# A change to a kernel

A Trainium2 kernel in Tile for eight cores. Each change is traced through the code before it is run; then its result is given, and at the end why.

## The inputs

From the reference program:

~~~python
kernel_name = 'mk_adj_ffn_d2_adj_r2_a02c66'
~~~

The reference program's inputs, by name, type and shape, before any split over the cores:

~~~text
x: bfloat16 [128, 64, 128]
adj: bfloat16 [128, 64, 64]
L0_gnn_W: bfloat16 [128, 128]
L0_gnn_a: bfloat16 [256, 1]
L0_ffn_Wr: bfloat16 [128, 8]
L0_ffn_W1s: bfloat16 [128, 512]
L0_ffn_b1s: bfloat16 [512]
L0_ffn_W2s: bfloat16 [512, 128]
L0_ffn_b2s: bfloat16 [128]
L0_ffn_W1p: bfloat16 [8, 128, 512]
L0_ffn_b1p: bfloat16 [8, 512]
L0_ffn_W2p: bfloat16 [8, 512, 128]
L0_ffn_b2p: bfloat16 [8, 128]
L1_gnn_W_t: bfloat16 [128, 128]
L1_gnn_b_t: bfloat16 [128]
L1_gnn_W_h: bfloat16 [128, 128]
L1_gnn_theta: bfloat16 [128, 128]
L1_ffn_Wg: bfloat16 [128, 8]
L1_ffn_bg: bfloat16 [8]
L1_ffn_W1: bfloat16 [8, 128, 256]
L1_ffn_b1: bfloat16 [8, 256]
L1_ffn_W2: bfloat16 [8, 256, 128]
L1_ffn_b2: bfloat16 [8, 128]
~~~

## The kernel

This version passes the check below.

~~~python
from contextlib import ExitStack
from concourse import mybir
from concourse.masks import make_identity
BF = mybir.dt.bfloat16
F32 = mybir.dt.float32
ACT = mybir.ActivationFunctionType
ALU = mybir.AluOpType
AX = mybir.AxisListType
D = 128
GR = [(0, 2), (2, 3), (5, 3)]
TIE = 2.0 ** -20
def input_shard_spec():
    ax = ("core_a", "core_b", "hbm")
    return {"x": (ax, None, None), "adj": (ax, None, None)}
def kernel(tc, ins, outs):
    nc = tc.nc
    out = outs[0]
    with ExitStack() as es:
        cp = es.enter_context(tc.sbuf_pool(name="const", bufs=1))
        hp = es.enter_context(tc.sbuf_pool(name="hid", bufs=3))
        pu = es.enter_context(tc.psum_pool(name="pu", bufs=2))
        pd = es.enter_context(tc.psum_pool(name="pd", bufs=2))
        pm = es.enter_context(tc.psum_pool(name="pm", bufs=2))
        def cst(shape, dt, name):
            return cp.tile(shape, dt, name=name)
        def pmt(shape, dt):
            return pm.tile(shape, dt, name="mm")
        x_v = ins["x"].rearrange("(k b) t d -> (b t) k d", b=2)
        adj_v = ins["adj"].rearrange("(k b) i j -> (b i) k j", b=2)
        x_sb = cst([128, 8, D], BF, "x")
        adj_sb = cst([128, 8, 64], BF, "adj")
        W_sb = cst([128, D], BF, "W0")
        a_sb = cst([128, 2], BF, "a0")
        Wr_sb = cst([128, 8], BF, "Wr")
        b1raw = cst([52, 128], BF, "b1raw")
        b2cat = cst([9, D], BF, "b2cat")
        W1 = cst([128, 9, 512], BF, "W1")
        W2 = cst([128, 9, 4, D], BF, "W2")
        G3 = cst([128, 3, D], BF, "G3")
        bt = cst([1, D], BF, "bt")
        Wg_sb = cst([128, 8], BF, "Wg")
        bg = cst([1, 8], BF, "bg")
        b2r = cst([8, D], BF, "b2r")
        V1 = cst([128, 8, 256], BF, "V1")
        V2 = cst([128, 8, 2, D], BF, "V2")
        def ldx(g):
            k0, n = GR[g]
            nc.sync.dma_start(x_sb[:, k0:k0 + n, :], x_v[:, k0:k0 + n, :])
        ldx(0)
        nc.scalar.dma_start(adj_sb[:], adj_v)
        nc.sync.dma_start(W_sb[:], ins["L0_gnn_W"][:, :])
        nc.sync.dma_start(a_sb[:], ins["L0_gnn_a"].rearrange("(c f) o -> f (c o)", c=2))
        ldx(1)
        ldx(2)
        nc.sync.dma_start(b1raw[0:4, :], ins["L0_ffn_b1s"].rearrange("(c f) -> c f", c=4))
        nc.sync.dma_start(b1raw[4:36, :], ins["L0_ffn_b1p"].rearrange("e (c f) -> (e c) f", c=4))
        nc.sync.dma_start(b1raw[36:52, :], ins["L1_ffn_b1"].rearrange("e (c f) -> (e c) f", c=2))
        nc.sync.dma_start(Wr_sb[:], ins["L0_ffn_Wr"][:, :])
        nc.sync.dma_start(W1[:, 0, :], ins["L0_ffn_W1s"][:, :])
        nc.sync.dma_start(W2[:, 0, :, :], ins["L0_ffn_W2s"].rearrange("(c f) d -> f c d", c=4))
        nc.sync.dma_start(b2cat[0:8, :], ins["L0_ffn_b2p"][:, :])
        nc.sync.dma_start(b2cat[8:9, :], ins["L0_ffn_b2s"].rearrange("(o d) -> o d", o=1))
        for e in range(8):
            nc.sync.dma_start(W1[:, 1 + e, :], ins["L0_ffn_W1p"][e, :, :])
            nc.sync.dma_start(W2[:, 1 + e, :, :], ins["L0_ffn_W2p"][e, :, :].rearrange("(c f) d -> f c d", c=4))
        nc.sync.dma_start(G3[:, 0, :], ins["L1_gnn_theta"][:, :])
        nc.sync.dma_start(G3[:, 1, :], ins["L1_gnn_W_t"][:, :])
        nc.sync.dma_start(G3[:, 2, :], ins["L1_gnn_W_h"][:, :])
        nc.sync.dma_start(bt[:], ins["L1_gnn_b_t"].rearrange("(o d) -> o d", o=1))
        nc.sync.dma_start(Wg_sb[:], ins["L1_ffn_Wg"][:, :])
        nc.sync.dma_start(bg[:], ins["L1_ffn_bg"].rearrange("(o d) -> o d", o=1))
        nc.sync.dma_start(b2r[:], ins["L1_ffn_b2"][:, :])
        nc.sync.dma_start(V1[:], ins["L1_ffn_W1"].rearrange("e d f -> d e f"))
        nc.sync.dma_start(V2[:], ins["L1_ffn_W2"].rearrange("e (c f) d -> f e c d", c=2))
        nc.scalar.preload_act_table_set("natural_log_exp_and_others")
        ident = cst([128, 128], BF, "ident")
        make_identity(nc, ident[:])
        eps6 = cst([128, 1], F32, "eps6")
        nc.vector.memset(eps6[:], 1e-6)
        eps5 = cst([128, 1], F32, "eps5")
        nc.vector.memset(eps5[:], 1e-5)
        mhalf = cst([128, 8], F32, "mhalf")
        nc.vector.memset(mhalf[:], -0.5)
        ones1 = cst([1, 128], BF, "ones1")
        nc.vector.memset(ones1[:], 1.0)
        P_bd = cst([128, 8, 128], BF, "Pbd")
        nc.gpsimd.memset(P_bd[:], 0.0)
        A_bd = cst([128, 8, 128], BF, "Abd")
        nc.gpsimd.memset(A_bd[:], 0.0)
        tie = cst([128, 8], F32, "tie")
        nc.gpsimd.iota(tie[:], pattern=[[1, 8]], base=0, channel_multiplier=0, allow_small_or_imprecise_dtypes=True)
        nc.gpsimd.tensor_scalar(tie[:], tie[:], -TIE, None, op0=ALU.mult)
        mT = [cst([9, 8, 128], BF, f"mT{i}") for i in range(2)]
        nc.gpsimd.memset(mT[0][:], 1.0)
        WT_ps = pmt([128, 128], BF)
        nc.tensor.transpose(WT_ps[:], W_sb[:], ident[:])
        WT = cst([128, 128], BF, "WT")
        nc.vector.tensor_copy(WT[:], WT_ps[:])
        wa_ps = pmt([128, 2], F32)
        nc.tensor.matmul(wa_ps[:], lhsT=WT[:], rhs=a_sb[:], start=True, stop=True)
        wa = cst([128, 2, 64], BF, "wa")
        nc.vector.tensor_copy(wa[:], wa_ps[:].unsqueeze(2).to_broadcast([128, 2, 64]))
        ladj = cst([128, 8, 64], F32, "ladj")
        xn = {}
        xT = {}
        for i in "abcd":
            xn[i] = cst([128, 8, D], BF, f"xn{i}")
            xT[i] = cst([128, 8, 128], BF, f"xT{i}")
        stt = cst([128, 4, 8, 6], F32, "stats")
        mvt = cst([128, 4, 8, 2], F32, "mv")
        rst = cst([128, 4, 8], F32, "rstd")
        x1 = cst([128, 8, D], F32, "x1")
        x2 = cst([128, 8, D], F32, "x2")
        x2m = cst([128, 8, D], F32, "x2m")
        x3 = cst([128, 8, D], F32, "x3")
        x4 = cst([128, 8, D], F32, "x4")
        yo = cst([128, 8, D], BF, "yo")
        def layernorm(g, src, l, fast=False):
            k0, n = GR[g]
            s = slice(k0, k0 + n)
            li = "abcd".index(l)
            for k in range(k0, k0 + n):
                nc.vector.bn_stats(stt[:, li, k, :], src[:, k, :])
            for k in range(k0, k0 + n):
                nc.vector.bn_aggr(mvt[:, li, k, :], stt[:, li, k, :])
            rs = rst[:, li, s]
            if fast:
                nc.scalar.activation(rs, mvt[:, li, s, 1], ACT.Ln, bias=eps5[:])
                nc.scalar.activation(rs, rs, ACT.Exp, scale=-0.5)
            else:
                nc.vector.tensor_scalar(rs, mvt[:, li, s, 1], 1e-5, None, op0=ALU.add)
                nc.gpsimd.tensor_tensor(rs, rs, mhalf[:, 0:n], op=ALU.pow)
            for k in range(k0, k0 + n):
                eng = nc.vector if (fast and k % 2 == 0) else nc.gpsimd
                eng.tensor_scalar(xn[l][:, k, :], src[:, k, :], mvt[:, li, k, 0:1], rst[:, li, k:k + 1],
                                  op0=ALU.subtract, op1=ALU.mult)
            ps = pmt([128, n, 128], BF)
            for k in range(n):
                nc.tensor.transpose(ps[:, k, :], xn[l][:, k0 + k, :], ident[:])
            nc.vector.tensor_copy(xT[l][:, s, :], ps[:])
        e_t = cst([128, 8, 64], F32, "e")
        rl = cst([128, 8, 64], F32, "rl")
        mx = cst([128, 8], F32, "mx")
        sm = cst([128, 8], F32, "sm")
        wh = cst([128, 8, D], BF, "wh")
        pt = cst([128, 8, 128], BF, "pt")
        def gnn0(g):
            k0, n = GR[g]
            s = slice(k0, k0 + n)
            nc.scalar.activation(ladj[:, s, :], adj_sb[:, s, :], ACT.Ln, bias=eps6[:], scale=1.0)
            layernorm(g, x_sb, "a", fast=True)
            xt = xT["a"]
            z = pmt([128, n, 64], F32)
            nc.tensor.matmul(z[0:64, :, :], lhsT=wa[:, 1, :], rhs=xt[:, s, 0:64], start=True, stop=False, skip_group_check=True)
            nc.tensor.matmul(z[64:128, :, :], lhsT=wa[:, 1, :], rhs=xt[:, s, 64:128], start=True, stop=False, skip_group_check=True)
            for k in range(n):
                nc.tensor.matmul(z[:, k, :], lhsT=xt[:, k0 + k, :], rhs=wa[:, 0, :], start=False, stop=(k == n - 1), skip_group_check=True)
            wh_ps = pd.tile([128, n, D], F32, name="dn")
            for k in range(n):
                nc.tensor.matmul(wh_ps[:, k, :], lhsT=xt[:, k0 + k, :], rhs=W_sb[:], start=True, stop=True)
            e = e_t[:, s, :]
            nc.scalar.activation(rl[:, s, :], z[:], ACT.Relu, scale=0.8)
            nc.vector.scalar_tensor_tensor(e, z[:], 0.2, ladj[:, s, :], op0=ALU.mult, op1=ALU.add)
            nc.vector.tensor_tensor(e, e, rl[:, s, :], op=ALU.add)
            nc.vector.tensor_reduce(mx[:, s], e, axis=AX.X, op=ALU.max)
            nc.vector.tensor_tensor(e, e, mx[:, s].unsqueeze(2).to_broadcast([128, n, 64]), op=ALU.subtract)
            for b in range(2):
                q = slice(64 * b, 64 * b + 64)
                nc.scalar.activation(P_bd[q, s, q], e_t[q, s, :], ACT.Exp)
            nc.scalar.copy(wh[:, s, :], wh_ps[:])
            pt_ps = pmt([128, n, 128], BF)
            for k in range(n):
                nc.tensor.transpose(pt_ps[:, k, :], P_bd[:, k0 + k, :], ident[:])
            nc.vector.tensor_copy(pt[:, s, :], pt_ps[:])
            nc.vector.tensor_reduce(sm[:, s], P_bd[:, s, :], axis=AX.X, op=ALU.add)
            nc.vector.reciprocal(sm[:, s], sm[:, s])
            o_ps = pu.tile([128, n, D], F32, name="up")
            for k in range(n):
                nc.tensor.matmul(o_ps[:, k, :], lhsT=pt[:, k0 + k, :], rhs=wh[:, k0 + k, :], start=True, stop=True)
            for k in range(n):
                nc.vector.scalar_tensor_tensor(x1[:, k0 + k, :], o_ps[:, k, :], sm[:, k0 + k:k0 + k + 1], x_sb[:, k0 + k, :], op0=ALU.mult, op1=ALU.add)
        AT = cst([128, 8, 128], BF, "AT")
        def adjnorm():
            nrm = cst([128, 8], F32, "nrm")
            nc.vector.tensor_reduce(nrm[:], adj_sb[:], axis=AX.X, op=ALU.add)
            nc.vector.tensor_scalar(nrm[:], nrm[:], 1e-6, None, op0=ALU.add)
            nc.gpsimd.tensor_tensor(nrm[:], nrm[:], mhalf[:], op=ALU.pow)
            for k in range(8):
                for b in range(2):
                    q = slice(b * 64, b * 64 + 64)
                    nc.gpsimd.tensor_scalar(A_bd[q, k, q], adj_sb[q, k, :], nrm[q, k:k + 1], None, op0=ALU.mult)
            for h in range(2):
                ps = pmt([128, 4, 128], BF)
                for k in range(4):
                    nc.tensor.transpose(ps[:, k, :], A_bd[:, h * 4 + k, :], ident[:])
                nc.vector.tensor_tensor(AT[:, h * 4:h * 4 + 4, :], ps[:],
                                        nrm[:, h * 4:h * 4 + 4].unsqueeze(2).to_broadcast([128, 4, 128]), op=ALU.mult)
        lg = [cst([128, 8, 8], F32, f"lg{i}") for i in range(2)]
        m8 = [cst([128, 8, 8], F32, f"m8{i}") for i in range(2)]
        mk = [cst([128, 8, 8], F32, f"mk{i}") for i in range(2)]
        mkb = [cst([128, 8, 8], BF, f"mkb{i}") for i in range(2)]
        cc_t = cst([128, 8], F32, "cc")
        dd_t = cst([128, 8, 8], F32, "dd")
        def router(g, i, xt, Wsb, bias):
            k0, n = GR[g]
            s = slice(k0, k0 + n)
            ps = pmt([128, n, 8], F32)
            for k in range(n):
                nc.tensor.matmul(ps[:, k, :], lhsT=xt[:, k0 + k, :], rhs=Wsb[:], start=True, stop=True)
            l = lg[i][:, s, :]
            nc.vector.tensor_tensor(l, ps[:], bias[:].unsqueeze(1).to_broadcast([128, n, 8]), op=ALU.add)
            for k in range(k0, k0 + n):
                nc.vector.max(m8[i][:, k, :], lg[i][:, k, :])
            m = mk[i][:, s, :]
            m2 = m8[i][:, s, 1:2].to_broadcast([128, n, 8])
            nc.vector.tensor_tensor(m, l, m2, op=ALU.is_ge)
            if i == 0:
                nc.vector.tensor_tensor(cc_t[:, s], m8[i][:, s, 0], m8[i][:, s, 1], op=ALU.add)
                d = dd_t[:, s, :]
                nc.vector.scalar_tensor_tensor(d, cc_t[:, s].unsqueeze(2).to_broadcast([128, n, 8]), -0.5, l, op0=ALU.mult, op1=ALU.add)
                nc.scalar.activation(d, d, ACT.Tanh)
                nc.vector.tensor_scalar(d, d, 0.5, 0.5, op0=ALU.mult, op1=ALU.add)
                nc.vector.tensor_tensor(m, m, d, op=ALU.mult)
            nc.gpsimd.tensor_copy(mkb[i][:, s, :], m)
            t_ps = pmt([8, n, 128], BF)
            for k in range(n):
                nc.tensor.transpose(t_ps[:, k, :], mkb[i][:, k0 + k, :], ident[:])
            nc.vector.tensor_copy(mT[i][0:8, s, :], t_ps[:])
        def expert(gs, xt, w1, w2, b1col, nch, extra=None):
            k0 = GR[gs[0]][0]
            n = sum(GR[g][1] for g in gs)
            T = n * 128
            hT = hp.tile([128, nch, 640], BF, name=f"hT{nch}")
            xf = xt[:, k0:k0 + n, :].rearrange("p k t -> p (k t)")
            for c in range(nch):
                up = pu.tile([128, 640], F32, name="up")
                for t0 in range(0, T, 512):
                    t1 = min(T, t0 + 512)
                    nc.tensor.matmul(up[:, t0:t1], lhsT=w1[:, c * 128:(c + 1) * 128], rhs=xf[:, t0:t1], start=True, stop=True)
                nc.scalar.activation(hT[:, c, 0:T], up[:, 0:T], ACT.Gelu, bias=b1T[:, b1col + c:b1col + c + 1], scale=1.0)
            res = []
            for g in gs:
                g0, gn = GR[g]
                dn = pd.tile([128, gn, D], F32, name="dn")
                for k in range(gn):
                    kk = g0 - k0 + k
                    for c in range(nch):
                        nc.tensor.matmul(dn[:, k, :], lhsT=hT[:, c, kk * 128:(kk + 1) * 128], rhs=w2[:, c, :],
                                         start=(c == 0), stop=(c == nch - 1 and extra is None))
                    if extra is not None:
                        nc.tensor.matmul(dn[:, k, :], lhsT=extra[0][:, g0 + k, :], rhs=extra[1][:], start=False, stop=True)
                res.append((g, dn))
            return res
        def l0_step(gs, e):
            if e < 0:
                for g, dn in expert(gs, xT["b"], W1[:, 0, :], W2[:, 0, :, :], 0, 4, extra=(mT[0], b2cat)):
                    k0, n = GR[g]
                    nc.vector.tensor_tensor(x2[:, k0:k0 + n, :], dn[:], x1[:, k0:k0 + n, :], op=ALU.add)
                return
            for g, dn in expert(gs, xT["b"], W1[:, 1 + e, :], W2[:, 1 + e, :, :], 4 + 4 * e, 4):
                k0, n = GR[g]
                for k in range(n):
                    kk = k0 + k
                    nc.vector.scalar_tensor_tensor(x2[:, kk, :], dn[:, k, :], mk[0][:, kk, e:e + 1], x2[:, kk, :], op0=ALU.mult, op1=ALU.add)
        def l1_step(gs, e):
            for g, dn in expert(gs, xT["d"], V1[:, e, :], V2[:, e, :, :], 36 + 2 * e, 2):
                k0, n = GR[g]
                for k in range(n):
                    kk = k0 + k
                    dst = yo if e == 7 else x4
                    nc.vector.scalar_tensor_tensor(dst[:, kk, :], dn[:, k, :], mk[1][:, kk, e:e + 1], x4[:, kk, :], op0=ALU.mult, op1=ALU.add)
        f_t = cst([128, 8, D], BF, "f")
        th_t = cst([128, 8, D], F32, "th")
        o_t = cst([128, 8, D], F32, "o")
        mn_t = cst([128, 8, D], F32, "mn")
        pre_t = cst([128, 8, D], F32, "pre")
        def gnn1(g):
            k0, n = GR[g]
            s = slice(k0, k0 + n)
            nc.gpsimd.tensor_scalar(x2m[:, s, :], x2[:, s, :], -2.0, None, op0=ALU.add)
            layernorm(g, x2, "c")
            xt = xT["c"]
            f_ps = pmt([128, n, D], F32)
            for k in range(n):
                nc.tensor.matmul(f_ps[:, k, :], lhsT=xt[:, k0 + k, :], rhs=G3[:, 0, :], start=True, stop=True)
            nc.vector.tensor_copy(f_t[:, s, :], f_ps[:])
            t_ps = pmt([128, n, D], F32)
            for k in range(n):
                nc.tensor.matmul(t_ps[:, k, :], lhsT=xt[:, k0 + k, :], rhs=G3[:, 1, :], start=True, stop=False)
                nc.tensor.matmul(t_ps[:, k, :], lhsT=ones1[:], rhs=bt[:], start=False, stop=True)
            th = th_t[:, s, :]
            nc.scalar.activation(th, t_ps[:], ACT.Tanh, scale=0.5)
            d_ps = pmt([128, n, D], F32)
            for k in range(n):
                nc.tensor.matmul(d_ps[:, k, :], lhsT=AT[:, k0 + k, :], rhs=f_t[:, k0 + k, :], start=True, stop=False)
                nc.tensor.matmul(d_ps[:, k, :], lhsT=xt[:, k0 + k, :], rhs=nWh[:], start=False, stop=True)
            h_ps = pmt([128, n, D], F32)
            for k in range(n):
                nc.tensor.matmul(h_ps[:, k, :], lhsT=xt[:, k0 + k, :], rhs=G3[:, 2, :], start=True, stop=True)
            o = o_t[:, s, :]
            mn = mn_t[:, s, :]
            nc.vector.scalar_tensor_tensor(th, th, 1.0, d_ps[:], op0=ALU.add, op1=ALU.mult)
            nc.vector.scalar_tensor_tensor(o, th, 0.5, h_ps[:], op0=ALU.mult, op1=ALU.add)
            nc.vector.tensor_scalar(mn, o, 0.0, 0.5, op0=ALU.min, op1=ALU.mult)
            nc.scalar.activation(mn, mn, ACT.Tanh, scale=-1.0)
            nc.vector.scalar_tensor_tensor(pre_t[:, s, :], o, 0.0, x2m[:, s, :], op0=ALU.max, op1=ALU.add)
            nc.vector.tensor_scalar(mn, mn, 1.0, None, op0=ALU.add)
            nc.vector.reciprocal(mn, mn)
            nc.vector.scalar_tensor_tensor(x3[:, s, :], mn, 2.0, pre_t[:, s, :], op0=ALU.mult, op1=ALU.add)
        def pre1(g):
            k0, n = GR[g]
            s = slice(k0, k0 + n)
            layernorm(g, x3, "d")
            router(g, 1, xT["d"], Wg_sb, bgt)
            y_ps = pmt([128, n, D], F32)
            for k in range(n):
                nc.tensor.matmul(y_ps[:, k, :], lhsT=mT[1][0:8, k0 + k, :], rhs=b2r[:], start=True, stop=True)
            nc.vector.tensor_tensor(x4[:, s, :], y_ps[:], x3[:, s, :], op=ALU.add)
        out_v = out.rearrange("(r k b) t d -> (b t) r k d", r=8, b=2)
        def exchange(i, k0, n):
            every = cst([128, 8, n, D], BF, f"every{i}")
            ev = every[:].rearrange("p r k d -> p r (k d)")
            with tc.collective(replica_groups=[list(range(8))], shared_outs=[ev], sems=1) as cc:
                (recv,) = cc.sems
                inc = cc.remote_dma_broadcast_einops(ev, yo[:, k0:k0 + n, :].rearrange("p k d -> p (k d)"), remote_sem=recv, repeat="R p f -> S p R f")
                cc.wait_inc(recv, inc, acquire=[ev])
            for r in range(8):
                nc.sync.dma_start(out_v[:, r, k0:k0 + n, :], every[:, r, :, :])
        gnn0(0)
        layernorm(0, x1, "b")
        gnn0(1)
        b1T_ps = pmt([128, 52], BF)
        nc.tensor.transpose(b1T_ps[:], b1raw[:], ident[0:52, 0:52])
        b1T = cst([128, 52], F32, "b1T")
        nc.vector.tensor_copy(b1T[:], b1T_ps[:])
        gnn0(2)
        router(0, 0, xT["b"], Wr_sb, tie)
        l0_step([0], -1)
        layernorm(1, x1, "b")
        router(1, 0, xT["b"], Wr_sb, tie)
        l0_step([0], 0)
        l0_step([1], -1)
        l0_step([1], 0)
        layernorm(2, x1, "b")
        router(2, 0, xT["b"], Wr_sb, tie)
        nWh = cst([128, D], BF, "nWh")
        nc.gpsimd.tensor_scalar(nWh[:], G3[:, 2, :], -1.0, None, op0=ALU.mult)
        bg_ps = pmt([128, 8], F32)
        nc.tensor.matmul(bg_ps[:], lhsT=ones1[:], rhs=bg[:], start=True, stop=True)
        bgt = cst([128, 8], F32, "bgt")
        nc.vector.tensor_tensor(bgt[:], bg_ps[:], tie[:], op=ALU.add)
        adjnorm()
        for e in range(1, 8):
            l0_step([0, 1], e)
        gnn1(0)
        gnn1(1)
        pre1(0)
        pre1(1)
        for e in range(-1, 8):
            l0_step([2], e)
        gnn1(2)
        pre1(2)
        for e in range(8):
            l1_step([0, 1], e)
        exchange(0, 0, 5)
        for e in range(8):
            l1_step([2], e)
        exchange(1, 5, 3)
~~~

## The check

Each version is built for the chip and then run in the instruction-level simulator with its race detector on. The run must end, and the outputs must be finite and agree with the reference within bounds. A version can fail by a data race, a semaphore race, a deadlock, NaN or inf, wrong values, a read of memory that it has not written, or a refusal by the build. The simulator fills memory that was never written with NaN and refuses most reads of bytes that still belong to an earlier tile. Tile gives a tile its slot at its first write; tiles of one tag take their slots in the order in which the code first writes them, while other ready work may be reordered; a deadlock over slots is found when the kernel is built.

## Change 1, to the kernel above

~~~diff
--- before.py
+++ after.py
@@ -6,29 +6,62 @@
 ACT = mybir.ActivationFunctionType
 ALU = mybir.AluOpType
 AX = mybir.AxisListType
+ENG = mybir.EngineType
 D = 128
-GR = [(0, 2), (2, 3), (5, 3)]
+GR = [(0, 2), (2, 4), (6, 2)]
 TIE = 2.0 ** -20
 def input_shard_spec():
     ax = ("core_a", "core_b", "hbm")
     return {"x": (ax, None, None), "adj": (ax, None, None)}
+class Weaver:
+    def __init__(self):
+        self.flags = {}
+        self.now = 0.0
+    def set(self, flag, lat=0.0):
+        self.flags[flag] = self.now + lat
+    def run(self, streams):
+        st = [[t, i, g, None] for i, (t, g) in enumerate(streams)]
+        while st:
+            ready = []
+            for s in st:
+                if s[3] is None:
+                    ready.append((s[0], s[1], s))
+                elif s[3] in self.flags:
+                    ready.append((max(s[0], self.flags[s[3]]), s[1], s))
+            assert ready, [s[3] for s in st]
+            t, _, s = min(ready, key=lambda r: r[:2])
+            self.now = max(self.now, t)
+            s[3] = None
+            try:
+                y = next(s[2])
+            except StopIteration:
+                st.remove(s)
+                continue
+            if isinstance(y, str):
+                s[0], s[3] = t, y
+            else:
+                s[0] = t + y
 def kernel(tc, ins, outs):
     nc = tc.nc
     out = outs[0]
     with ExitStack() as es:
         cp = es.enter_context(tc.sbuf_pool(name="const", bufs=1))
         hp = es.enter_context(tc.sbuf_pool(name="hid", bufs=3))
+        tp = es.enter_context(tc.sbuf_pool(name="tmp", bufs=3))
         pu = es.enter_context(tc.psum_pool(name="pu", bufs=2))
         pd = es.enter_context(tc.psum_pool(name="pd", bufs=2))
         pm = es.enter_context(tc.psum_pool(name="pm", bufs=2))
+        es.enter_context(tc.manual_schedule(engines={ENG.PE, ENG.Activation, ENG.DVE, ENG.Pool, ENG.SP}))
         def cst(shape, dt, name):
             return cp.tile(shape, dt, name=name)
         def pmt(shape, dt):
             return pm.tile(shape, dt, name="mm")
         x_v = ins["x"].rearrange("(k b) t d -> (b t) k d", b=2)
         adj_v = ins["adj"].rearrange("(k b) i j -> (b i) k j", b=2)
+        adj_b = ins["adj"].rearrange("(k b) i j -> b i k j", b=2)
         x_sb = cst([128, 8, D], BF, "x")
         adj_sb = cst([128, 8, 64], BF, "adj")
+        A_bd = cst([128, 8, 128], BF, "Abd")
         W_sb = cst([128, D], BF, "W0")
         a_sb = cst([128, 2], BF, "a0")
         Wr_sb = cst([128, 8], BF, "Wr")
@@ -43,35 +76,41 @@
         b2r = cst([8, D], BF, "b2r")
         V1 = cst([128, 8, 256], BF, "V1")
         V2 = cst([128, 8, 2, D], BF, "V2")
-        def ldx(g):
-            k0, n = GR[g]
-            nc.sync.dma_start(x_sb[:, k0:k0 + n, :], x_v[:, k0:k0 + n, :])
-        ldx(0)
-        nc.scalar.dma_start(adj_sb[:], adj_v)
-        nc.sync.dma_start(W_sb[:], ins["L0_gnn_W"][:, :])
-        nc.sync.dma_start(a_sb[:], ins["L0_gnn_a"].rearrange("(c f) o -> f (c o)", c=2))
-        ldx(1)
-        ldx(2)
-        nc.sync.dma_start(b1raw[0:4, :], ins["L0_ffn_b1s"].rearrange("(c f) -> c f", c=4))
-        nc.sync.dma_start(b1raw[4:36, :], ins["L0_ffn_b1p"].rearrange("e (c f) -> (e c) f", c=4))
+        def ldx(eng, g):
+            k0, n = GR[g]
+            eng.dma_start(x_sb[:, k0:k0 + n, :], x_v[:, k0:k0 + n, :])
+        def lda(eng, g):
+            k0, n = GR[g]
+            eng.dma_start(adj_sb[:, k0:k0 + n, :], adj_v[:, k0:k0 + n, :])
+        ldx(nc.sync, 0)
+        nc.scalar.dma_start(W_sb[:], ins["L0_gnn_W"][:, :])
+        lda(nc.sync, 0)
+        nc.scalar.dma_start(a_sb[:], ins["L0_gnn_a"].rearrange("(c f) o -> f (c o)", c=2))
+        ldx(nc.sync, 1)
+        lda(nc.sync, 1)
+        nc.sync.dma_start(Wr_sb[:], ins["L0_ffn_Wr"][:, :])
+        nc.sync.dma_start(b1raw[0:32, :], ins["L0_ffn_b1p"].rearrange("e (c f) -> (e c) f", c=4))
+        nc.sync.dma_start(b1raw[32:36, :], ins["L0_ffn_b1s"].rearrange("(c f) -> c f", c=4))
         nc.sync.dma_start(b1raw[36:52, :], ins["L1_ffn_b1"].rearrange("e (c f) -> (e c) f", c=2))
-        nc.sync.dma_start(Wr_sb[:], ins["L0_ffn_Wr"][:, :])
-        nc.sync.dma_start(W1[:, 0, :], ins["L0_ffn_W1s"][:, :])
-        nc.sync.dma_start(W2[:, 0, :, :], ins["L0_ffn_W2s"].rearrange("(c f) d -> f c d", c=4))
+        def lde(e):
+            w1 = ins["L0_ffn_W1s"][:, :] if e == 8 else ins["L0_ffn_W1p"][e, :, :]
+            w2 = ins["L0_ffn_W2s"] if e == 8 else ins["L0_ffn_W2p"][e, :, :]
+            nc.sync.dma_start(W1[:, e, :], w1)
+            nc.sync.dma_start(W2[:, e, :, :], w2.rearrange("(c f) d -> f c d", c=4))
+        lde(0)
+        lde(1)
+        ldx(nc.sync, 2)
+        lda(nc.sync, 2)
+        for e in range(2, 9):
+            lde(e)
         nc.sync.dma_start(b2cat[0:8, :], ins["L0_ffn_b2p"][:, :])
         nc.sync.dma_start(b2cat[8:9, :], ins["L0_ffn_b2s"].rearrange("(o d) -> o d", o=1))
-        for e in range(8):
-            nc.sync.dma_start(W1[:, 1 + e, :], ins["L0_ffn_W1p"][e, :, :])
-            nc.sync.dma_start(W2[:, 1 + e, :, :], ins["L0_ffn_W2p"][e, :, :].rearrange("(c f) d -> f c d", c=4))
-        nc.sync.dma_start(G3[:, 0, :], ins["L1_gnn_theta"][:, :])
-        nc.sync.dma_start(G3[:, 1, :], ins["L1_gnn_W_t"][:, :])
-        nc.sync.dma_start(G3[:, 2, :], ins["L1_gnn_W_h"][:, :])
+        for i, nm in enumerate(["theta", "W_t", "W_h"]):
+            nc.sync.dma_start(G3[:, i, :], ins["L1_gnn_" + nm][:, :])
         nc.sync.dma_start(bt[:], ins["L1_gnn_b_t"].rearrange("(o d) -> o d", o=1))
         nc.sync.dma_start(Wg_sb[:], ins["L1_ffn_Wg"][:, :])
         nc.sync.dma_start(bg[:], ins["L1_ffn_bg"].rearrange("(o d) -> o d", o=1))
         nc.sync.dma_start(b2r[:], ins["L1_ffn_b2"][:, :])
-        nc.sync.dma_start(V1[:], ins["L1_ffn_W1"].rearrange("e d f -> d e f"))
-        nc.sync.dma_start(V2[:], ins["L1_ffn_W2"].rearrange("e (c f) d -> f e c d", c=2))
         nc.scalar.preload_act_table_set("natural_log_exp_and_others")
         ident = cst([128, 128], BF, "ident")
         make_identity(nc, ident[:])
@@ -79,27 +118,24 @@
         nc.vector.memset(eps6[:], 1e-6)
         eps5 = cst([128, 1], F32, "eps5")
         nc.vector.memset(eps5[:], 1e-5)
-        mhalf = cst([128, 8], F32, "mhalf")
-        nc.vector.memset(mhalf[:], -0.5)
         ones1 = cst([1, 128], BF, "ones1")
         nc.vector.memset(ones1[:], 1.0)
+        onec = cst([128, 1], BF, "onec")
+        nc.vector.memset(onec[:], 1.0)
         P_bd = cst([128, 8, 128], BF, "Pbd")
-        nc.gpsimd.memset(P_bd[:], 0.0)
-        A_bd = cst([128, 8, 128], BF, "Abd")
-        nc.gpsimd.memset(A_bd[:], 0.0)
+        nc.vector.memset(P_bd[:], 0.0)
+        mhalf = cst([128, 8], F32, "mhalf")
+        nc.gpsimd.memset(mhalf[:], -0.5)
         tie = cst([128, 8], F32, "tie")
         nc.gpsimd.iota(tie[:], pattern=[[1, 8]], base=0, channel_multiplier=0, allow_small_or_imprecise_dtypes=True)
         nc.gpsimd.tensor_scalar(tie[:], tie[:], -TIE, None, op0=ALU.mult)
         mT = [cst([9, 8, 128], BF, f"mT{i}") for i in range(2)]
-        nc.gpsimd.memset(mT[0][:], 1.0)
-        WT_ps = pmt([128, 128], BF)
-        nc.tensor.transpose(WT_ps[:], W_sb[:], ident[:])
-        WT = cst([128, 128], BF, "WT")
-        nc.vector.tensor_copy(WT[:], WT_ps[:])
-        wa_ps = pmt([128, 2], F32)
-        nc.tensor.matmul(wa_ps[:], lhsT=WT[:], rhs=a_sb[:], start=True, stop=True)
+        W = Weaver()
+        b1T = cst([128, 52], F32, "b1T")
         wa = cst([128, 2, 64], BF, "wa")
-        nc.vector.tensor_copy(wa[:], wa_ps[:].unsqueeze(2).to_broadcast([128, 2, 64]))
+        nWh = cst([128, D], BF, "nWh")
+        bgt = cst([128, 8], F32, "bgt")
+        AT = cst([128, 8, 128], BF, "AT")
         ladj = cst([128, 8, 64], F32, "ladj")
         xn = {}
         xT = {}
@@ -115,86 +151,148 @@
         x3 = cst([128, 8, D], F32, "x3")
         x4 = cst([128, 8, D], F32, "x4")
         yo = cst([128, 8, D], BF, "yo")
+        def prep_wa():
+            WT_ps = pmt([128, 128], BF)
+            nc.tensor.transpose(WT_ps[:], W_sb[:], ident[:])
+            WT = cst([128, 128], BF, "WT")
+            nc.vector.tensor_copy(WT[:], WT_ps[:])
+            wa_ps = pmt([128, 2], F32)
+            nc.tensor.matmul(wa_ps[:], lhsT=WT[:], rhs=a_sb[:], start=True, stop=True)
+            nc.vector.tensor_copy(wa[:], wa_ps[:].unsqueeze(2).to_broadcast([128, 2, 64]))
+        def prep_b1():
+            b1T_ps = pmt([128, 52], BF)
+            nc.tensor.transpose(b1T_ps[:], b1raw[:], ident[0:52, 0:52])
+            nc.vector.tensor_copy(b1T[:], b1T_ps[:])
         def layernorm(g, src, l, fast=False):
             k0, n = GR[g]
             s = slice(k0, k0 + n)
             li = "abcd".index(l)
             for k in range(k0, k0 + n):
                 nc.vector.bn_stats(stt[:, li, k, :], src[:, k, :])
+                yield 0.2
             for k in range(k0, k0 + n):
                 nc.vector.bn_aggr(mvt[:, li, k, :], stt[:, li, k, :])
             rs = rst[:, li, s]
             if fast:
+                yield 0.2 + 0.08 * n
                 nc.scalar.activation(rs, mvt[:, li, s, 1], ACT.Ln, bias=eps5[:])
                 nc.scalar.activation(rs, rs, ACT.Exp, scale=-0.5)
+                yield 0.6
             else:
                 nc.vector.tensor_scalar(rs, mvt[:, li, s, 1], 1e-5, None, op0=ALU.add)
                 nc.gpsimd.tensor_tensor(rs, rs, mhalf[:, 0:n], op=ALU.pow)
+                yield 0.7 + 0.25 * n
             for k in range(k0, k0 + n):
-                eng = nc.vector if (fast and k % 2 == 0) else nc.gpsimd
+                eng = nc.vector if (g == 0 and fast and k % 2 == 0) else nc.gpsimd
                 eng.tensor_scalar(xn[l][:, k, :], src[:, k, :], mvt[:, li, k, 0:1], rst[:, li, k:k + 1],
                                   op0=ALU.subtract, op1=ALU.mult)
+            yield 0.4 if (g == 0 and fast) else 0.3 + 0.24 * n
             ps = pmt([128, n, 128], BF)
             for k in range(n):
                 nc.tensor.transpose(ps[:, k, :], xn[l][:, k0 + k, :], ident[:])
             nc.vector.tensor_copy(xT[l][:, s, :], ps[:])
+            yield 0.45 + 0.14 * n
         e_t = cst([128, 8, 64], F32, "e")
-        rl = cst([128, 8, 64], F32, "rl")
         mx = cst([128, 8], F32, "mx")
         sm = cst([128, 8], F32, "sm")
         wh = cst([128, 8, D], BF, "wh")
         pt = cst([128, 8, 128], BF, "pt")
+        def bc(v, n, m):
+            return v.unsqueeze(2).to_broadcast([128, n, m])
         def gnn0(g):
             k0, n = GR[g]
             s = slice(k0, k0 + n)
-            nc.scalar.activation(ladj[:, s, :], adj_sb[:, s, :], ACT.Ln, bias=eps6[:], scale=1.0)
-            layernorm(g, x_sb, "a", fast=True)
+            if g == 0:
+                prep_wa()
+            yield from layernorm(g, x_sb, "a", fast=g < 2)
+            if g < 2:
+                nc.scalar.activation(ladj[:, s, :], adj_sb[:, s, :], ACT.Ln, bias=eps6[:], scale=1.0)
             xt = xT["a"]
             z = pmt([128, n, 64], F32)
             nc.tensor.matmul(z[0:64, :, :], lhsT=wa[:, 1, :], rhs=xt[:, s, 0:64], start=True, stop=False, skip_group_check=True)
             nc.tensor.matmul(z[64:128, :, :], lhsT=wa[:, 1, :], rhs=xt[:, s, 64:128], start=True, stop=False, skip_group_check=True)
             for k in range(n):
                 nc.tensor.matmul(z[:, k, :], lhsT=xt[:, k0 + k, :], rhs=wa[:, 0, :], start=False, stop=(k == n - 1), skip_group_check=True)
-            wh_ps = pd.tile([128, n, D], F32, name="dn")
+            wh_ps = pmt([128, n, D], F32)
             for k in range(n):
                 nc.tensor.matmul(wh_ps[:, k, :], lhsT=xt[:, k0 + k, :], rhs=W_sb[:], start=True, stop=True)
+            yield 0.3 + 0.15 * n
             e = e_t[:, s, :]
-            nc.scalar.activation(rl[:, s, :], z[:], ACT.Relu, scale=0.8)
-            nc.vector.scalar_tensor_tensor(e, z[:], 0.2, ladj[:, s, :], op0=ALU.mult, op1=ALU.add)
-            nc.vector.tensor_tensor(e, e, rl[:, s, :], op=ALU.add)
+            nc.vector.tensor_scalar(e, z[:], 0.2, None, op0=ALU.mult)
+            nc.vector.tensor_tensor(e, e, z[:], op=ALU.max)
+            nc.vector.tensor_tensor(e, e, ladj[:, s, :], op=ALU.add)
             nc.vector.tensor_reduce(mx[:, s], e, axis=AX.X, op=ALU.max)
-            nc.vector.tensor_tensor(e, e, mx[:, s].unsqueeze(2).to_broadcast([128, n, 64]), op=ALU.subtract)
-            for b in range(2):
-                q = slice(64 * b, 64 * b + 64)
-                nc.scalar.activation(P_bd[q, s, q], e_t[q, s, :], ACT.Exp)
-            nc.scalar.copy(wh[:, s, :], wh_ps[:])
+            nc.vector.tensor_tensor(e, e, bc(mx[:, s], n, 64), op=ALU.subtract)
+            if g == 0:
+                nc.scalar.copy(wh[:, s, :], wh_ps[:])
+            else:
+                nc.vector.tensor_copy(wh[:, s, :], wh_ps[:])
+            yield 0.5 + 0.4 * n
+            if g == 0:
+                for b in range(2):
+                    q = slice(64 * b, 64 * b + 64)
+                    nc.scalar.activation(P_bd[q, s, q], e_t[q, s, :], ACT.Exp)
+                yield 0.7
+            else:
+                nc.scalar.activation(e, e, ACT.Tanh, scale=-0.5)
+                yield 0.5
+                nc.gpsimd.tensor_scalar(e, e, 1.0, None, op0=ALU.add)
+                yield 0.6
+                nc.vector.reciprocal(e, e)
+                yield 0.5
+                for b in range(2):
+                    q = slice(64 * b, 64 * b + 64)
+                    nc.gpsimd.tensor_scalar(P_bd[q, s, q], e_t[q, s, :], 2.0, -1.0, op0=ALU.mult, op1=ALU.add)
+                yield 0.6
             pt_ps = pmt([128, n, 128], BF)
             for k in range(n):
                 nc.tensor.transpose(pt_ps[:, k, :], P_bd[:, k0 + k, :], ident[:])
             nc.vector.tensor_copy(pt[:, s, :], pt_ps[:])
-            nc.vector.tensor_reduce(sm[:, s], P_bd[:, s, :], axis=AX.X, op=ALU.add)
-            nc.vector.reciprocal(sm[:, s], sm[:, s])
-            o_ps = pu.tile([128, n, D], F32, name="up")
+            yield 0.45 + 0.14 * n
+            s_ps = pmt([128, n], F32)
+            for k in range(n):
+                nc.tensor.matmul(s_ps[:, k:k + 1], lhsT=pt[:, k0 + k, :], rhs=onec[:], start=True, stop=True)
+            o_ps = pmt([128, n, D], F32)
             for k in range(n):
                 nc.tensor.matmul(o_ps[:, k, :], lhsT=pt[:, k0 + k, :], rhs=wh[:, k0 + k, :], start=True, stop=True)
+            nc.vector.reciprocal(sm[:, s], s_ps[:])
+            yield 0.4
             for k in range(n):
                 nc.vector.scalar_tensor_tensor(x1[:, k0 + k, :], o_ps[:, k, :], sm[:, k0 + k:k0 + k + 1], x_sb[:, k0 + k, :], op0=ALU.mult, op1=ALU.add)
-        AT = cst([128, 8, 128], BF, "AT")
+                yield 0.26
+            if g == 0:
+                prep_b1()
+            yield from layernorm(g, x1, "b", fast=g == 0)
+            W.set(f"l0{g}")
+            yield from router(g, 0, xT["b"], Wr_sb, tie)
         def adjnorm():
+            yield "l00"
+            nc.gpsimd.memset(A_bd[0:64, :, 64:128], 0.0)
+            nc.gpsimd.memset(A_bd[64:128, :, 0:64], 0.0)
+            for b in range(2):
+                q = slice(b * 64, b * 64 + 64)
+                nc.sync.dma_start(A_bd[q, :, q], adj_b[b])
+            nc.gpsimd.memset(mT[0][:], 1.0)
+            nc.sync.dma_start(V1[:], ins["L1_ffn_W1"].rearrange("e d f -> d e f"))
+            nc.sync.dma_start(V2[:], ins["L1_ffn_W2"].rearrange("e (c f) d -> f e c d", c=2))
+            yield "l01"
+            yield 2.0
             nrm = cst([128, 8], F32, "nrm")
-            nc.vector.tensor_reduce(nrm[:], adj_sb[:], axis=AX.X, op=ALU.add)
+            nc.vector.tensor_reduce(nrm[:], A_bd[:], axis=AX.X, op=ALU.add)
             nc.vector.tensor_scalar(nrm[:], nrm[:], 1e-6, None, op0=ALU.add)
             nc.gpsimd.tensor_tensor(nrm[:], nrm[:], mhalf[:], op=ALU.pow)
-            for k in range(8):
-                for b in range(2):
-                    q = slice(b * 64, b * 64 + 64)
-                    nc.gpsimd.tensor_scalar(A_bd[q, k, q], adj_sb[q, k, :], nrm[q, k:k + 1], None, op0=ALU.mult)
+            nc.gpsimd.tensor_tensor(A_bd[:], A_bd[:], bc(nrm[:], 8, 128), op=ALU.mult)
+            nc.gpsimd.tensor_scalar(nWh[:], G3[:, 2, :], -1.0, None, op0=ALU.mult)
+            yield 7.0
             for h in range(2):
                 ps = pmt([128, 4, 128], BF)
                 for k in range(4):
                     nc.tensor.transpose(ps[:, k, :], A_bd[:, h * 4 + k, :], ident[:])
-                nc.vector.tensor_tensor(AT[:, h * 4:h * 4 + 4, :], ps[:],
-                                        nrm[:, h * 4:h * 4 + 4].unsqueeze(2).to_broadcast([128, 4, 128]), op=ALU.mult)
+                nc.vector.tensor_tensor(AT[:, h * 4:h * 4 + 4, :], ps[:], bc(nrm[:, h * 4:h * 4 + 4], 4, 128), op=ALU.mult)
+                yield 1.0
+            bg_ps = pmt([128, 8], F32)
+            nc.tensor.matmul(bg_ps[:], lhsT=ones1[:], rhs=bg[:], start=True, stop=True)
+            nc.vector.tensor_tensor(bgt[:], bg_ps[:], tie[:], op=ALU.add)
         lg = [cst([128, 8, 8], F32, f"lg{i}") for i in range(2)]
         m8 = [cst([128, 8, 8], F32, f"m8{i}") for i in range(2)]
         mk = [cst([128, 8, 8], F32, f"mk{i}") for i in range(2)]
@@ -209,66 +307,110 @@
                 nc.tensor.matmul(ps[:, k, :], lhsT=xt[:, k0 + k, :], rhs=Wsb[:], start=True, stop=True)
             l = lg[i][:, s, :]
             nc.vector.tensor_tensor(l, ps[:], bias[:].unsqueeze(1).to_broadcast([128, n, 8]), op=ALU.add)
+            yield 0.3
             for k in range(k0, k0 + n):
                 nc.vector.max(m8[i][:, k, :], lg[i][:, k, :])
             m = mk[i][:, s, :]
             m2 = m8[i][:, s, 1:2].to_broadcast([128, n, 8])
             nc.vector.tensor_tensor(m, l, m2, op=ALU.is_ge)
+            yield 0.2
             if i == 0:
                 nc.vector.tensor_tensor(cc_t[:, s], m8[i][:, s, 0], m8[i][:, s, 1], op=ALU.add)
                 d = dd_t[:, s, :]
-                nc.vector.scalar_tensor_tensor(d, cc_t[:, s].unsqueeze(2).to_broadcast([128, n, 8]), -0.5, l, op0=ALU.mult, op1=ALU.add)
+                nc.vector.scalar_tensor_tensor(d, bc(cc_t[:, s], n, 8), -0.5, l, op0=ALU.mult, op1=ALU.add)
+                yield 0.3
                 nc.scalar.activation(d, d, ACT.Tanh)
+                yield 0.3
                 nc.vector.tensor_scalar(d, d, 0.5, 0.5, op0=ALU.mult, op1=ALU.add)
                 nc.vector.tensor_tensor(m, m, d, op=ALU.mult)
+            W.set(f"mk{i}{g}")
             nc.gpsimd.tensor_copy(mkb[i][:, s, :], m)
+            yield 0.8
             t_ps = pmt([8, n, 128], BF)
             for k in range(n):
                 nc.tensor.transpose(t_ps[:, k, :], mkb[i][:, k0 + k, :], ident[:])
             nc.vector.tensor_copy(mT[i][0:8, s, :], t_ps[:])
-        def expert(gs, xt, w1, w2, b1col, nch, extra=None):
+            yield 0.4 + 0.14 * n
+            W.set(f"mT{i}{g}")
+        hts = {0: cst([128, 3, 4, 768], BF, "h0"), 1: cst([128, 3, 2, 768], BF, "h1")}
+        def combine(layer, g, e, dn):
+            k0, n = GR[g]
+            s = slice(k0, k0 + n)
+            if layer == 0 and e == 8:
+                nc.vector.tensor_tensor(x2[:, s, :], dn[:], x2[:, s, :], op=ALU.add)
+                W.set(f"x2{g}", 0.8)
+                return
+            if layer == 1 and e == 7:
+                for k in range(n):
+                    kk = k0 + k
+                    nc.vector.scalar_tensor_tensor(yo[:, kk, :], dn[:, k, :], mk[1][:, kk, e:e + 1], x4[:, kk, :], op0=ALU.mult, op1=ALU.add)
+                W.set(f"yo{g}", 0.8)
+                return
+            tmp = tp.tile([128, n, D], F32, name="tmp")
+            nc.vector.tensor_tensor(tmp[:], dn[:], bc(mk[layer][:, s, e], n, D), op=ALU.mult)
+            acc = x4 if layer else x2
+            src = x1 if layer == 0 and e == 0 else acc
+            nc.gpsimd.tensor_tensor(acc[:, s, :], src[:, s, :], tmp[:], op=ALU.add)
+        def downs(layer, gs, e, h, hi):
+            nch = 2 if layer else 4
+            w2 = V2[:, e, :, :] if layer else W2[:, e, :, :]
             k0 = GR[gs[0]][0]
-            n = sum(GR[g][1] for g in gs)
-            T = n * 128
-            hT = hp.tile([128, nch, 640], BF, name=f"hT{nch}")
-            xf = xt[:, k0:k0 + n, :].rearrange("p k t -> p (k t)")
-            for c in range(nch):
-                up = pu.tile([128, 640], F32, name="up")
-                for t0 in range(0, T, 512):
-                    t1 = min(T, t0 + 512)
-                    nc.tensor.matmul(up[:, t0:t1], lhsT=w1[:, c * 128:(c + 1) * 128], rhs=xf[:, t0:t1], start=True, stop=True)
-                nc.scalar.activation(hT[:, c, 0:T], up[:, 0:T], ACT.Gelu, bias=b1T[:, b1col + c:b1col + c + 1], scale=1.0)
-            res = []
             for g in gs:
                 g0, gn = GR[g]
                 dn = pd.tile([128, gn, D], F32, name="dn")
+                ex = layer == 0 and e == 8
                 for k in range(gn):
-                    kk = g0 - k0 + k
+                    t = slice((g0 - k0 + k) * 128, (g0 - k0 + k + 1) * 128)
                     for c in range(nch):
-                        nc.tensor.matmul(dn[:, k, :], lhsT=hT[:, c, kk * 128:(kk + 1) * 128], rhs=w2[:, c, :],
-                                         start=(c == 0), stop=(c == nch - 1 and extra is None))
-                    if extra is not None:
-                        nc.tensor.matmul(dn[:, k, :], lhsT=extra[0][:, g0 + k, :], rhs=extra[1][:], start=False, stop=True)
-                res.append((g, dn))
-            return res
-        def l0_step(gs, e):
-            if e < 0:
-                for g, dn in expert(gs, xT["b"], W1[:, 0, :], W2[:, 0, :, :], 0, 4, extra=(mT[0], b2cat)):
-                    k0, n = GR[g]
-                    nc.vector.tensor_tensor(x2[:, k0:k0 + n, :], dn[:], x1[:, k0:k0 + n, :], op=ALU.add)
-                return
-            for g, dn in expert(gs, xT["b"], W1[:, 1 + e, :], W2[:, 1 + e, :, :], 4 + 4 * e, 4):
-                k0, n = GR[g]
-                for k in range(n):
-                    kk = k0 + k
-                    nc.vector.scalar_tensor_tensor(x2[:, kk, :], dn[:, k, :], mk[0][:, kk, e:e + 1], x2[:, kk, :], op0=ALU.mult, op1=ALU.add)
-        def l1_step(gs, e):
-            for g, dn in expert(gs, xT["d"], V1[:, e, :], V2[:, e, :, :], 36 + 2 * e, 2):
-                k0, n = GR[g]
-                for k in range(n):
-                    kk = k0 + k
-                    dst = yo if e == 7 else x4
-                    nc.vector.scalar_tensor_tensor(dst[:, kk, :], dn[:, k, :], mk[1][:, kk, e:e + 1], x4[:, kk, :], op0=ALU.mult, op1=ALU.add)
+                        nc.tensor.matmul(dn[:, k, :], lhsT=h[:, hi, c, t], rhs=w2[:, c, :], start=(c == 0), stop=(c == nch - 1 and not ex))
+                        last = k == gn - 1 and c == nch - 1
+                        if c == nch - 1 and ex:
+                            nc.tensor.matmul(dn[:, k, :], lhsT=mT[0][:, g0 + k, :], rhs=b2cat[:], start=False, stop=True)
+                        if last:
+                            combine(layer, g, e, dn)
+                        yield
+            return
+        def main(steps):
+            pend = None
+            pn = 0
+            cnt = [0, 0]
+            for layer, gs, e, waits in steps:
+                for f in waits:
+                    if f not in W.flags and pend is not None:
+                        for _ in pend:
+                            pass
+                        pend = None
+                    yield f
+                nch = 2 if layer else 4
+                w1 = V1[:, e, :] if layer else W1[:, e, :]
+                b0 = 36 + 2 * e if layer else 4 * e
+                k0 = GR[gs[0]][0]
+                n = sum(GR[g][1] for g in gs)
+                T = n * 128
+                h = hts[layer]
+                hi = cnt[layer] % 3
+                cnt[layer] += 1
+                xf = xT["d" if layer else "b"][:, k0:k0 + n, :].rearrange("p k t -> p (k t)")
+                for c in range(nch):
+                    up = pu.tile([128, 1024], F32, name="up")
+                    for t0 in range(0, T, 512):
+                        t1 = min(T, t0 + 512)
+                        nc.tensor.matmul(up[:, t0:t1], lhsT=w1[:, c * 128:(c + 1) * 128], rhs=xf[:, t0:t1], start=True, stop=True)
+                    nc.scalar.activation(h[:, hi, c, 0:T], up[:, 0:T], ACT.Gelu, bias=b1T[:, b0 + c:b0 + c + 1], scale=1.0)
+                    if pend is not None:
+                        q = -(-pn // (nch - c)) if c < nch - 1 else pn
+                        for _ in range(q):
+                            next(pend, None)
+                        pn -= q
+                    yield 0.144 + T * 0.000833
+                if pend is not None:
+                    for _ in pend:
+                        pass
+                pend = downs(layer, gs, e, h, hi)
+                pn = n * nch
+                yield f"mk{layer}{gs[-1]}"
+            for _ in pend:
+                pass
         f_t = cst([128, 8, D], BF, "f")
         th_t = cst([128, 8, D], F32, "th")
         o_t = cst([128, 8, D], F32, "o")
@@ -277,41 +419,49 @@
         def gnn1(g):
             k0, n = GR[g]
             s = slice(k0, k0 + n)
+            yield f"x2{g}"
+            yield from layernorm(g, x2, "c")
             nc.gpsimd.tensor_scalar(x2m[:, s, :], x2[:, s, :], -2.0, None, op0=ALU.add)
-            layernorm(g, x2, "c")
             xt = xT["c"]
             f_ps = pmt([128, n, D], F32)
             for k in range(n):
                 nc.tensor.matmul(f_ps[:, k, :], lhsT=xt[:, k0 + k, :], rhs=G3[:, 0, :], start=True, stop=True)
             nc.vector.tensor_copy(f_t[:, s, :], f_ps[:])
+            yield 0.2
             t_ps = pmt([128, n, D], F32)
             for k in range(n):
                 nc.tensor.matmul(t_ps[:, k, :], lhsT=xt[:, k0 + k, :], rhs=G3[:, 1, :], start=True, stop=False)
                 nc.tensor.matmul(t_ps[:, k, :], lhsT=ones1[:], rhs=bt[:], start=False, stop=True)
             th = th_t[:, s, :]
             nc.scalar.activation(th, t_ps[:], ACT.Tanh, scale=0.5)
+            yield 0.5 + 0.2 * n
             d_ps = pmt([128, n, D], F32)
             for k in range(n):
                 nc.tensor.matmul(d_ps[:, k, :], lhsT=AT[:, k0 + k, :], rhs=f_t[:, k0 + k, :], start=True, stop=False)
                 nc.tensor.matmul(d_ps[:, k, :], lhsT=xt[:, k0 + k, :], rhs=nWh[:], start=False, stop=True)
+            yield 0.5
             h_ps = pmt([128, n, D], F32)
             for k in range(n):
                 nc.tensor.matmul(h_ps[:, k, :], lhsT=xt[:, k0 + k, :], rhs=G3[:, 2, :], start=True, stop=True)
             o = o_t[:, s, :]
             mn = mn_t[:, s, :]
             nc.vector.scalar_tensor_tensor(th, th, 1.0, d_ps[:], op0=ALU.add, op1=ALU.mult)
+            yield 0.1
             nc.vector.scalar_tensor_tensor(o, th, 0.5, h_ps[:], op0=ALU.mult, op1=ALU.add)
+            yield 0.1
             nc.vector.tensor_scalar(mn, o, 0.0, 0.5, op0=ALU.min, op1=ALU.mult)
+            yield 0.3 + 0.35 * n
             nc.scalar.activation(mn, mn, ACT.Tanh, scale=-1.0)
             nc.vector.scalar_tensor_tensor(pre_t[:, s, :], o, 0.0, x2m[:, s, :], op0=ALU.max, op1=ALU.add)
+            yield 0.3 + 0.12 * n
             nc.vector.tensor_scalar(mn, mn, 1.0, None, op0=ALU.add)
             nc.vector.reciprocal(mn, mn)
+            yield 0.1
             nc.vector.scalar_tensor_tensor(x3[:, s, :], mn, 2.0, pre_t[:, s, :], op0=ALU.mult, op1=ALU.add)
-        def pre1(g):
-            k0, n = GR[g]
-            s = slice(k0, k0 + n)
-            layernorm(g, x3, "d")
-            router(g, 1, xT["d"], Wg_sb, bgt)
+            yield 0.3
+            yield from layernorm(g, x3, "d")
+            W.set(f"l1{g}")
+            yield from router(g, 1, xT["d"], Wg_sb, bgt)
             y_ps = pmt([128, n, D], F32)
             for k in range(n):
                 nc.tensor.matmul(y_ps[:, k, :], lhsT=mT[1][0:8, k0 + k, :], rhs=b2r[:], start=True, stop=True)
@@ -326,43 +476,23 @@
                 cc.wait_inc(recv, inc, acquire=[ev])
             for r in range(8):
                 nc.sync.dma_start(out_v[:, r, k0:k0 + n, :], every[:, r, :, :])
-        gnn0(0)
-        layernorm(0, x1, "b")
-        gnn0(1)
-        b1T_ps = pmt([128, 52], BF)
-        nc.tensor.transpose(b1T_ps[:], b1raw[:], ident[0:52, 0:52])
-        b1T = cst([128, 52], F32, "b1T")
-        nc.vector.tensor_copy(b1T[:], b1T_ps[:])
-        gnn0(2)
-        router(0, 0, xT["b"], Wr_sb, tie)
-        l0_step([0], -1)
-        layernorm(1, x1, "b")
-        router(1, 0, xT["b"], Wr_sb, tie)
-        l0_step([0], 0)
-        l0_step([1], -1)
-        l0_step([1], 0)
-        layernorm(2, x1, "b")
-        router(2, 0, xT["b"], Wr_sb, tie)
-        nWh = cst([128, D], BF, "nWh")
-        nc.gpsimd.tensor_scalar(nWh[:], G3[:, 2, :], -1.0, None, op0=ALU.mult)
-        bg_ps = pmt([128, 8], F32)
-        nc.tensor.matmul(bg_ps[:], lhsT=ones1[:], rhs=bg[:], start=True, stop=True)
-        bgt = cst([128, 8], F32, "bgt")
-        nc.vector.tensor_tensor(bgt[:], bg_ps[:], tie[:], op=ALU.add)
-        adjnorm()
-        for e in range(1, 8):
-            l0_step([0, 1], e)
-        gnn1(0)
-        gnn1(1)
-        pre1(0)
-        pre1(1)
-        for e in range(-1, 8):
-            l0_step([2], e)
-        gnn1(2)
-        pre1(2)
-        for e in range(8):
-            l1_step([0, 1], e)
-        exchange(0, 0, 5)
-        for e in range(8):
-            l1_step([2], e)
-        exchange(1, 5, 3)
+        def ex01():
+            yield "yo1"
+            exchange(0, 0, 6)
+        def ex2():
+            yield "yo2"
+            exchange(1, 6, 2)
+        def mainstream():
+            yield "l00"
+            steps = [(0, [0], e, []) for e in range(4)]
+            steps += [(0, [1], e, ["l01"] if e == 0 else []) for e in range(4)]
+            steps += [(0, [0, 1], e, []) for e in range(4, 8)]
+            steps += [(0, [0, 1], 8, ["mT00", "mT01"])]
+            steps += [(0, [2], e, ["l02"] if e == 0 else ["mT02"] if e == 8 else []) for e in range(9)]
+            steps += [(1, [0, 1], e, ["l10", "l11"] if e == 0 else []) for e in range(8)]
+            steps += [(1, [2], e, ["l12"] if e == 0 else []) for e in range(8)]
+            yield from main(steps)
+        W.run([
+            (0.0, gnn0(0)), (0.0, mainstream()), (0.5, gnn0(1)), (0.0, adjnorm()), (9.0, gnn0(2)),
+            (0.0, gnn1(0)), (0.0, gnn1(1)), (0.0, gnn1(2)), (0.0, ex01()), (0.0, ex2()),
+        ])
~~~

### Trace

1. The diff in order.
   - Groups become (0,2), (2,4), (6,2). A `Weaver` orders the generator streams, and `manual_schedule` names five engines.
   - Loads are split per group. `b1raw` and W1/W2 put the shared expert at index 8. V1/V2 and `A_bd` loads move into `adjnorm`.
   - `P_bd` is zeroed on `nc.vector`. `rl` goes and `onec` is new.
   - `layernorm`, `gnn0`, `router`, `adjnorm` and `gnn1` become generators.
   - `gnn0` guards its Ln with `g < 2`, and uses a Tanh form of exp for g≥1. Its `wh_ps` and `o_ps` move to tag "mm".
   - `expert` becomes `main`, `downs` and `combine`, with h0/h1 rings of three, `tmp`, and "up" widened to 1024 columns.
   - The exchanges cover 6 and 2 blocks.

2. PSUM space. "up" is 1024 × 4 = 4096 bytes, so 2 banks × 2 slots = 4. "dn" is at most 4 × 128 × 4 = 2048 bytes, so 1 bank × 2 = 2. "mm" is at most 2048 bytes, so 2 banks. The sum is 8, which is exactly the Trainium skill's count of banks per partition. T is 768 for groups 0 and 1, cut at 512, so each matmul stays in one bank. The fit holds.

3. SBUF growth. h0 is 3·4·768·2 = 18432 bytes, h1 is 9216 and tmp 6144. The hid tiles (15360 + 7680) and rl (2048) go. The growth is under 10 KiB beside a const pool far below the limit.

4. Bias and weight indices. `b1raw[0:32]` holds the eight routed experts and `b1raw[32:36]` the shared one; `b0 = 4 * e` gives 32 at e=8. `lde(8)` loads W1s into slot 8. Layer 1 still starts at 36. Consistent.

5. Does the `mT[0]` memset in `adjnorm` land after router rows and erase them? `W.set("l00")` is done at time t, and `adjnorm` is ready at t, while router 0 writes `mT[0][0:8]` only after 0.3 + 0.2 + 0.3 + 0.3 + 0.8 = 1.9 more. The memset is traced first, and Tile orders the overlapping writes. Row 8 stays 1.0 for `b2cat`. Closed.

6. `A_bd`: the two memsets cover rows 0:64 columns 64:128 and rows 64:128 columns 0:64; the two DMAs cover the diagonal blocks. All 128 × 8 × 128 elements are written before the `tensor_reduce`. The Pool operands are all SBUF, so the Trainium skill's bar on GpSimd in PSUM is respected. `combine` also reads `dn` on `nc.vector` and gives Pool `tmp`, not `dn`.

7. x2 chain. At e=0 `src` is x1, and later `acc`. At e=8 `x2 + dn` closes it, with the `ex` matmul through `mT[0]`. The first x2 write comes before its first read. For x4, `gnn1` writes `y_ps + x3` in the step after `mT1`; `main` waits on "l1" flags and then "mk1", so whether the x4 write is traced before the first combine deserves a look. At most two `up` steps of the next expert separate them, and `downs` runs under the next expert's loop. The margin depends on the yields and is not settled here.

8. Softmax form for g≥1. With e ≤ 0, t = tanh(−e/2) and 2/(1+t) − 1 = exp(e). At the row maximum it gives 1, and the denominator lies in 1 to 2. Algebra sound.

9. Now the writers of `ladj`, by group. The only write is
   `if g < 2: nc.scalar.activation(ladj[:, s, :], adj_sb[:, s, :], ACT.Ln, ...)`.
   - g=0: s = 0:2, written.
   - g=1: s = 2:6, written.
   - g=2: s = 6:8, the guard is false, nothing is written.

   The reader is unguarded: `nc.vector.tensor_tensor(e, e, ladj[:, s, :], op=ALU.add)`. For g=2 it reads `ladj[:, 6:8, :]`, 128 floats per partition. Could another line fill them? `ladj = cst([128, 8, 64], F32, "ladj")` only allocates. No memset names it, `lda(nc.sync, 2)` fills `adj_sb`, and in the unchanged text `ladj` occurs only in `gnn0`. Before the change the Ln ran for every g, so blocks 5 to 7 were covered. The pool has bufs=1 and its own tag, so no earlier tile lies there either. The bytes hold the NaN fill when `gnn0(2)` (started at 9.0) reaches the add.

10. Consequence. The NaN would go into `mx`, Tanh and `P_bd[:, 6:8]`, then x1 and the output of blocks 6 and 7. The first event is the read of unwritten bytes, which no schedule avoids.

11. Slots of "mm" across yields. `gnn0` writes z and `wh_ps`, yields, then reads both, on DVE for g≥1. For g=0: stats 0 and 0.2, then 0.4, 0.76, 1.36, 1.76, z at 2.49, read 3.09, Exp 4.39, `pt_ps` at 5.09. For g=1: stats 0.5 to 1.1, then 1.3, 1.82, 2.42, 3.68, z and `wh_ps` at 4.69, read at 5.59. So group 0's `pt_ps` is traced at 5.09 while both slots hold group 1's tiles, and its DVE copy precedes their DVE readers. If DVE is kept strictly in code order, that is a cycle: the copy waits on the transposes, the transposes on a slot, the slot on DVE reads behind the copy. If ready work may pass, group 1's reads run first and it clears. What `manual_schedule` does with a blocked instruction is not printed.

12. `hi` rings. h0 rotates over 3; expert i+3 overwrites a slot whose downs were drained at the end of step i+1's trip. Ordered by Tile's tracking in any case.

13. Weighing. The unwritten `ladj[:, 6:8]` is certain from printed lines on every schedule. The slot cycle of step 11 would come earlier, at the build, but depends on an order the lines do not settle. The x4 margin is a lesser doubt. The forecast is a failure by a read of never-written memory, with deadlock the main rival.

Verdict before the run: it reads memory that it has not written, or goes out of bounds (chance of passing: 3 in 100).

### Result

The version deadlocked.

~~~text
concourse.bass_interp.DeadlockException: Deadlock detected!
Tile mm_307 (needed by I-308, InstMatmult from kernel.py::249) is waiting for a slot of tag 'mm' (without tag= or offset=, a tile's tag is its name) of pool 'pm' (bufs=2); all of that tag's slots are held by mm_295, mm_302.
If the tiles on a line above must be live at the same time, raise bufs= for their tag or give some of them another tag.
Core 0, ins I-309, InstMatmult from kernel.py::249 deadlocked waiting for instruction I-308, InstMatmult from kernel.py::249 to start in instruction I-309
Core 0, ins I-310, InstTensorCopy from kernel.py::250 deadlocked waiting for instruction I-309, InstMatmult from kernel.py::249 to complete in instruction I-310
Core 0, ins I-310, InstTensorCopy from kernel.py::250 deadlocked waiting for instruction I-308, InstMatmult from kernel.py::249 to complete in instruction I-310
Core 0, ins I-311, InstTensorScalarPtr from kernel.py::221 deadlocked waiting for instruction I-310, InstTensorCopy from kernel.py::250 to start in instruction I-311
Core 0, ins I-312, InstTensorTensor from kernel.py::222 deadlocked waiting for instruction I-311, InstTensorScalarPtr from kernel.py::221 to complete in instruction I-312
Core 0, ins I-313, InstTensorTensor from kernel.py::223 deadlocked waiting for instruction I-312, InstTensorTensor from kernel.py::222 to complete in instruction I-313
Core 0, ins I-314, InstTensorReduce from kernel.py::224 deadlocked waiting for instruction I-313, InstTensorTensor from kernel.py::223 to complete in instruction I-314
Core 0, ins I-315, InstTensorTensor from kernel.py::225 deadlocked waiting for instruction I-314, InstTensorReduce from kernel.py::224 to complete in instruction I-315
Core 0, ins I-315, InstTensorTensor from kernel.py::225 deadlocked waiting for instruction I-313, InstTensorTensor from kernel.py::223 to complete in instruction I-315
Core 0, ins I-316, InstTensorCopy from kernel.py::229 deadlocked
~~~

## Trying a fix

Step 11 found this slot cycle: mm_307 is group 0's `pt_ps`, mm_295 and mm_302 are group 1's `z` and `wh_ps`, and I-310, its copy, stands before I-311, which reads `z`. Yields over live "mm" tiles go, also for `o_ps`, `d_ps`, `h_ps`; step 9's `ladj` gap is filled.

~~~diff
--- before.py
+++ after.py
@@ -207,5 +207,6 @@
             yield from layernorm(g, x_sb, "a", fast=g < 2)
             if g < 2:
-                nc.scalar.activation(ladj[:, s, :], adj_sb[:, s, :], ACT.Ln, bias=eps6[:], scale=1.0)
+                sl = s if g == 0 else slice(k0, 8)
+                nc.scalar.activation(ladj[:, sl, :], adj_sb[:, sl, :], ACT.Ln, bias=eps6[:], scale=1.0)
             xt = xT["a"]
             z = pmt([128, n, 64], F32)
@@ -217,5 +218,4 @@
             for k in range(n):
                 nc.tensor.matmul(wh_ps[:, k, :], lhsT=xt[:, k0 + k, :], rhs=W_sb[:], start=True, stop=True)
-            yield 0.3 + 0.15 * n
             e = e_t[:, s, :]
             nc.vector.tensor_scalar(e, z[:], 0.2, None, op0=ALU.mult)
@@ -228,5 +228,5 @@
             else:
                 nc.vector.tensor_copy(wh[:, s, :], wh_ps[:])
-            yield 0.5 + 0.4 * n
+            yield 0.8 + 0.55 * n
             if g == 0:
                 for b in range(2):
@@ -257,8 +257,7 @@
                 nc.tensor.matmul(o_ps[:, k, :], lhsT=pt[:, k0 + k, :], rhs=wh[:, k0 + k, :], start=True, stop=True)
             nc.vector.reciprocal(sm[:, s], s_ps[:])
-            yield 0.4
             for k in range(n):
                 nc.vector.scalar_tensor_tensor(x1[:, k0 + k, :], o_ps[:, k, :], sm[:, k0 + k:k0 + k + 1], x_sb[:, k0 + k, :], op0=ALU.mult, op1=ALU.add)
-                yield 0.26
+            yield 0.4 + 0.26 * n
             if g == 0:
                 prep_b1()
@@ -440,5 +439,4 @@
                 nc.tensor.matmul(d_ps[:, k, :], lhsT=AT[:, k0 + k, :], rhs=f_t[:, k0 + k, :], start=True, stop=False)
                 nc.tensor.matmul(d_ps[:, k, :], lhsT=xt[:, k0 + k, :], rhs=nWh[:], start=False, stop=True)
-            yield 0.5
             h_ps = pmt([128, n, D], F32)
             for k in range(n):
@@ -447,7 +445,6 @@
             mn = mn_t[:, s, :]
             nc.vector.scalar_tensor_tensor(th, th, 1.0, d_ps[:], op0=ALU.add, op1=ALU.mult)
-            yield 0.1
             nc.vector.scalar_tensor_tensor(o, th, 0.5, h_ps[:], op0=ALU.mult, op1=ALU.add)
-            yield 0.1
+            yield 0.7
             nc.vector.tensor_scalar(mn, o, 0.0, 0.5, op0=ALU.min, op1=ALU.mult)
             yield 0.3 + 0.35 * n
~~~

No "mm" tile now lives across a yield, and no step holds more than two, so every slot wait points back in code order. PSUM stays at 8 banks. Each stream's total delay is kept, so the x4 write of group 1 comes 2.26 after "l11" and its first combine 2.35 after. `ladj` is written for blocks 2 to 7 in group 1. What remains is a hidden fault in the exchange under manual order or in the values. Chance of passing: 82 in 100.

The patched version passed the check.

The run confirms that the build no longer deadlocks and the check passes; the patched version was not run on a chip. It cures the fault and keeps the streams. It gives up the windows between the `z` and `wh_ps` matmuls and their reads, and those at `o_ps`, `d_ps` and `h_ps`; no run tested those last hunks alone. Group 1's Ln now also waits for group 2's adjacency load. The x4 margin, 2.26 against 2.35, stays narrow.

## Why change 1 failed

The message decides the rule that step 11 left open: DVE, listed in `manual_schedule`, keeps its traced order, so a ready read cannot pass a blocked copy. A slot wait is then safe where the readers of the tiles that hold the slots are traced before the instruction that waits.

The original kernel had no `manual_schedule`, traced each `gnn0(g)` in one straight run, and kept `wh_ps` in "dn" and `o_ps` in "up".

On a chip. The build stops while the instructions are being ordered, so no program exists and nothing reaches a chip.

The trace in hindsight. Step 11 had the cycle with the right times, but left it open: "What `manual_schedule` does with a blocked instruction is not printed." The call names `ENG.PE` and `ENG.DVE`, and the `Weaver` exists to choose the traced order; keeping that order is what the call is for.

Step 10 is false in "The first event is the read of unwritten bytes": a slot deadlock is found at the build, before any read is simulated. Step 13 put the order right (the slot cycle "would come earlier, at the build") but still forecast the read. Step 1 is also wrong that `A_bd` loads move: before the change `A_bd` was filled on Pool from `adj_sb`, and its two DMAs are new. Nothing in the failure turns on that.

Step 9's fault is real on the printed lines: with `g < 2`, nothing writes `ladj[:, 6:8, :]`. The deadlock masked it, so its failure was never run. The patched version mends it with `slice(k0, 8)`.

To carry over. When a change fixes engine order with `manual_schedule` and interleaves generator streams, check at each yield which tiles of a shared tag still await a reader, and whether another stream can trace an instruction that needs that tag's slot before that reader, so that it, or one that depends on it, stands ahead of the reader, or of work the reader needs, on an engine whose order is kept. Here the waiting transposes were on PE, and their copy stood ahead of the reader on DVE. A deadlock over slots at build comes before any simulated read.
